# A change to a kernel

A Trainium2 kernel in raw Bass. Each change is traced through the code before it is run; then its result is given, and at the end why.

## The inputs

From the reference program:

~~~python
kernel_name = 'mk_gps_d1_gnn_r8_5b1157'
~~~

The reference program's inputs, by name, type and shape:

~~~text
x: float32 [1250, 768]
src: int32 [40000]
dst: int32 [40000]
edge_type_3: int32 [40000]
L0_gnn_W1: float32 [3, 768, 768]
L0_gnn_q1: float32 [768, 4]
L0_gnn_k1: float32 [768, 4]
L0_gnn_b1: float32 [768]
L0_gnn_W2: float32 [3, 768, 768]
L0_gnn_q2: float32 [768, 1]
L0_gnn_k2: float32 [768, 1]
L0_gnn_b2: float32 [768]
L0_mix_W_qkv: float32 [768, 2304]
L0_mix_b_qkv: float32 [2304]
L0_mix_W_out: float32 [768, 768]
L0_mix_b_out: float32 [768]
L0_ffn_weight_t: int8 [768, 768]
L0_ffn_bias: float32 [768]
~~~

## The kernel

This version passes the check below. Parts that the changes do not touch are left out, as marked.

~~~python
from contextlib import ExitStack
import concourse.bass as bass
from concourse import mybir
F32 = mybir.dt.float32
F16 = mybir.dt.float16
BF16 = mybir.dt.bfloat16
I32 = mybir.dt.int32
I8 = mybir.dt.int8
U16 = mybir.dt.uint16
ALU = mybir.AluOpType
ACT = mybir.ActivationFunctionType
AX = mybir.AxisListType
ds = bass.ds
P = 128
N = 1250
D = 768
E = 40000
R = 3
H = 4
HD = D // H
K6 = D // P
NB = -(-N // P)
NPAD = NB * P
TAIL = N - (NB - 1) * P
WD = 42
WK = WD * R
NW = -(-N // WD)
ND = NW * WD
DB = 3 * WD
NDB = ND // DB
DTAIL = N - (NDB - 1) * DB
ET = 125
# ... lines 33 to 41 left out
NRG = 4
RG = NPAD // NRG
BIG = -1e30
GW = 2 * DB
WN = 21
NWN = ND // WN
KN = WN * R
QN = NB * KN
QH = QN // 2
NTAB = 64
GN = GW // WN
NG = ND // GW
# ... lines 54 to 56 left out
PW = 25
# ... lines 58 to 60 left out
def build(nc, x, src, dst, et, W1, q1, k1, b1, W2, q2, k2, b2, Wqkv, bqkv, Wo, bo, wf, bf, W1t, W2t, out):
    ctx = ExitStack()
    with ctx:
        def sem(name):
            return ctx.enter_context(nc.semaphore(name))
        base = 16512
        used = [base]
# ... lines 68 to 74 left out
        def place(name, shape, dt, offset):
            return nc.alloc_sbuf_tensor_at(name, shape, dt, offset=base + KEEP + -(-offset // 32) * 32)
# ... lines 77 to 81 left out
        neg_w = keep("neg_w", [P, NWN], F32, 4)
        kcol = keep("kcol", [P, NB, R * H], F32, 4)
        kcol_leak = keep("kcol_leak", [P, NB, R * H], F32, 4)
        mkt = keep("mkt", [P, H, NW], F32, 4)
# ... lines 86 to 103 left out
        assert used[0] <= base + KEEP, used
# ... lines 105 to 114 left out
        ev_t = [place(f"ev_t{j}", [P, CW], F32, 166400 + 1536 * j) for j in range(2)]
        ev_m = [place(f"ev_m{j}", [P, CW], F32, 169600 + 1536 * j) for j in range(2)]
        yt_hi = place("yt_hi", [P, K6, NPAD], F16, 98304)
        yt_lo = place("yt_lo", [P, K6, NPAD], F16, 98304 + 15360)
        q_t = [place(f"q_t{j}", [P, RG], F32, 129024 + 1280 * j) for j in range(2)]
        q_m = [place(f"q_m{j}", [P, RG], F32, 131584 + 1280 * j) for j in range(2)]
        kvd = place("kvd", [P, K6, P], F32, 134144)
        spread = place("spread", [2 * K6, K6, P], F32, 137216)
        rden = place("rden", [2 * K6, NPAD], F32, 129024)
        rbc = [place(f"rbc{j}", [P, RG], F32, 140288 + 1280 * j) for j in range(2)]
        yv = [place(f"yv{j}", [P, RG], F32, 142848 + 1280 * j) for j in range(2)]
# ... lines 126 to 131 stand in the diff
        b2_bc0 = place("b2_bc0", [P, D], F32, 173056)
        oh_q = place("oh_q", [P, OHS, QN], F16, 190720)
        oh_p = place("oh_p", [P, OHS, P], F16, 200800)
        cb = [place(f"cb{j}", [P, QN], U16, 185344 + 1280 * j) for j in range(2)]
        cc_ = [place(f"cc{j}", [P, QN], U16, 145408 + 1280 * j) for j in range(2)]
        ev = [place(f"ev{j}", [P, CW], F32, 67584 + 1536 * j) for j in range(2)]
        ev2 = [place(f"ev2_{j}", [P, 2, CW], F16, 67584 + 1536 * j) for j in range(2)]
        hn = [place(f"hn{j}", [P, NDB, CW], F32, 72288 + 15360 * j) for j in range(2)]
        kq2 = place("kq2", [2 * R, NPAD], F32, 82944)
        CT = place("CT", [P, NWN, NB, R, WN], U16, 127008)
        assert 127008 + NWN * QN * 2 <= 202900
        mt = [place(f"mt{j}", [P, NB, WK], BF16, 70656 + 2528 * j) for j in range(2)]
        mb = [place(f"mb{j}", [P, ND], BF16, 86816 + 2560 * j) for j in range(2)]
        kbc = place("kbc", [P, H, ND], F32, 91936)
        tt_junk = [place(f"tt_junk{j}", [P, ND], BF16, 112096 + 2528 * j) for j in range(H // 2)]
# ... lines 147 to 151 left out
        tbc = place("tbc", [P, 3, 2, NTAB], F32, 108864)
        srow = place("srow", [NTAB, 2, NT], F32, 110400)
        wlo = place("wlo", [NTAB, 2], F32, 112960)
        tix = place("tix", [NTAB, 2, NT], F32, 112992)
        ovl = place("ovl", [NTAB, NT], F32, 115552)
        wrk = place("wrk", [NTAB, NT], F32, 116832)
        tab = place("tab", [NTAB, 8], F32, 118112)
        tabi = place("tabi", [NTAB, 4], I32, 118144)
        ltri = place("ltri", [NTAB, NTAB], F32, 118176)
        e_blk = place("e_blk", [P, 3, ET], F32, 118432)
# ... lines 162 to 168 stand in the diff
        mx = place("mx", [32, H, WD], F32, 113376)
        mx2 = place("mx2", [32, H, WD], F32, 114048)
        tq = place("tq", [32, 2, R * H, WD], F32, 114720)
        xrh = [place(f"xrh{j}", [P, R, NB, XH], F32, (72288, 0)[j]) for j in range(2)]
        qbc = [place(f"qbc{j}", [P, 2, ND], F32, 95456 + 10080 * j) for j in range(2)]
        vb = [place(f"vb{j}", [P, ND], F32, 23168 + 5056 * j) for j in range(2)]
        tb = [place(f"tb{j}", [P, ND], F32, 33280 + 5056 * j) for j in range(2)]
        pf = [place(f"pf{j}", [P, ND + 4], F32, 43392 + 5056 * j) for j in range(2)]
        he = place("he", [P, NDB, HD + 1], F32, 53760)
        he_z = place("he_z", [P, NDB, 1], F32, 123296)
# ... lines 179 to 190 left out
        kbc2 = place("kbc2", [P, ND], F32, 101568)
        mb2 = [place(f"mb2_{j}", [P, ND], BF16, 106624 + 2560 * j) for j in range(2)]
        tt_junk2 = [place(f"tt_junk2_{j}", [P, ND], BF16, 111744 + 2560 * j) for j in range(2)]
        qr2 = place("qr2", [32, R, WD], F32, 116864)
        mr2 = place("mr2", [32, 1, WK], F32, 117376)
        al_2 = place("al_2", [32, R, 1, WD], F32, 117888)
        al2_2 = place("al2_2", [32, R, 1, WD], F32, 118400)
        mx_2 = place("mx_2", [32, 1, WD], F32, 118912)
        mx2_2 = place("mx2_2", [32, 1, WD], F32, 119104)
        tq2 = place("tq2", [32, 2, R, WD], F32, 119296)
# ... lines 201 to 208 left out
        ps = ctx.enter_context(nc.psum_tensor("ps", [P, 8, 512], F32))
# ... lines 210 to 216 left out
        kq_d = scratch("kq_d", (2 * R * H, NPAD), F32)
        kq2_d = scratch("kq2_d", (2 * R, NPAD), F32)
        mb_d = scratch("mb_d", (NW, WK, ND), BF16)
        ct_d = scratch("ct_d", (P, NWN, QN), U16)
        tab_d = scratch("tab_d", (1, 4 * NTAB), I32)
        tq_d = scratch("tq_d", (2, R * H, ND), F32)
        tq2_d = scratch("tq2_d", (2, R, ND), F32)
        h_d = scratch("h_d", (ND, D), F32)
        y_d = scratch("y_d", (ND, D), F32)
# ... lines 226 to 246 left out
        g_free = sem("g_free")
# ... lines 248 to 261 left out
        y_v = sem("y_v")
# ... lines 263 to 265 left out
        acc_out = sem("acc_out")
# ... lines 267 to 272 left out
        kc_done = sem("kc_done")
        kc_free = sem("kc_free")
        kl_done = sem("kl_done")
        kr_done = sem("kr_done")
        kr_out = sem("kr_out")
        kq_st = sem("kq_st")
        e_in = sem("e_in")
        e_step = sem("e_step")
        e_const = sem("e_const")
        e_tr = sem("e_tr")
        e_row = sem("e_row")
# ... lines 284 to 290 stand in the diff
        oh_free = sem("oh_free")
        ct_cnt = sem("ct_cnt")
        ct_ev = sem("ct_ev")
        ct_out = [sem(f"ct_out{j}") for j in range(2)]
        ct_in = [sem(f"ct_in{j}") for j in range(2)]
        mt_done = sem("mt_done")
        mt_tr = sem("mt_tr")
        mb_done = sem("mb_done")
        mb_out = [sem(f"mb_out{j}") for j in range(2)]
        mk_step = sem("mk_step")
        qr_in = sem("qr_in")
        t_tr = sem("t_tr")
        t_step = sem("t_step")
        tq_st = sem("tq_st")
# ... lines 305 to 350 left out
        def weights_free(eng, c):
            if c < C_Q:
                eng.wait_ge(g_done, NB * (c + 1))
            elif c < C_O:
                eng.wait_ge(q_done, 3 * NRG * (c - C_Q + 1))
# ... lines 356 to 358 left out
        def w1_segments():
            out, p = [], 0
            while p < NW // 2:
                def chunk(w):
                    return 2 * w // NB if w < PW else None
                q = p + 1
                while q < NW // 2 and q not in (1, NW // 2 - 1) and (chunk(2 * q), chunk(2 * q + 1)) == (chunk(2 * p), chunk(2 * p + 1)):
# ... lines 366 to 369 left out
        def window(eng, w, with_tile0=True):
            tile0 = eng.value_load(tabrow[0:1, ds(4 * w, 1)], min_val=0, max_val=NP - 3) if with_tile0 else None
            count = eng.value_load(tabrow[0:1, ds(4 * w + 1, 1)], min_val=3, max_val=NP)
            first = eng.value_load(tabrow[0:1, ds(4 * w + 2, 1)], min_val=0, max_val=NWN * NP)
            return tile0, count, first
        W_K, W_V, W_Q, W_A = 0, 2 * (NB // 2), 6 * (NB // 2), 6 * (NB // 2) + 2 * K6 + 1
        def att_window(n):
            return W_A + n - n // 4 if n % 4 != 3 and W_A + n - n // 4 < NWN else None
# ... lines 378 to 380 left out
        def load_windows(sp, w0, w1, which):
            sp.dma_start(CT[:, w0:w1, :, :, :].rearrange("p w a r d -> p (w a r d)"),
                         ct_d[:, w0:w1, :].rearrange("p w n -> p (w n)")).then_inc(ct_in[which], 16)
        def splittable(p1):
            return min(2 * R, min(4 * p1, 2 * PW) // NB + 2)
        def store_xr(sp, m, i, j):
            r, h0 = m // 2, m % 2 * 2
            sp.dma_start(xr_d[h0:h0 + 2, r, ds(i, 1), :, :].rearrange("h o p n -> p (o h) n"),
                         ev[j][:, :].rearrange("p (h n) -> p h n", h=2)).then_inc(ev_out[j], 16)
# ... lines 390 to 396 left out
        def load_table(sp, i):
            sp.dma_start(qbc[i % 2][:, :, :], tq_d[:, i % R * H + i // R, :].unsqueeze(0).to_broadcast([P, 2, ND])).then_inc(qb_in[i % 2], 16)
# ... lines 399 to 401 left out
        def store_h(sp, h, parts=(0, 1)):
# ... lines 403 to 412 left out
        def load_q2(sp, g):
            sp.dma_start(qb2[g % 2][:, :, :, :].rearrange("p s r d -> p (s r) d"),
                         tq2_d[:, :, g * GW:(g + 1) * GW].rearrange("s r d -> (s r) d").unsqueeze(0).to_broadcast([P, 2 * R, GW])
# ... lines 416 to 424 left out
        def store_out(sp, b):
            rows = DB if b < NDB - 1 else DTAIL
            sp.wait_ge(f_out, 2 * b + 2)
            sp.dma_start(out[b * DB:b * DB + rows, :], fx[0:rows, b, :]).then_inc(fo_st, 16)
        block = ctx.enter_context(nc.Block())
        @block.sync
        def _(sp):
            for a, arr in enumerate((src, dst, et)):
                rows = arr.rearrange("(t e) -> t e", e=ET)
                sp.dma_start(e_int[:, 0:2, a, :], rows[0:2 * P, :].rearrange("(c p) e -> p c e", p=P)).then_inc(e_in, 16)
                sp.dma_start(e_int[0:NT - 2 * P, 2, a, :], rows[2 * P:NT, :]).then_inc(e_in, 16)
# ... lines 436 to 438 left out
            sp.dma_start(bk_bc[:, :], bqkv[D:3 * D].unsqueeze(0).to_broadcast([P, 2 * D])).then_inc(bias_in, 16)
            sp.dma_start(bq_col[:, :], bqkv[0:D].rearrange("(k p) -> p k", p=P), allow_slow_non_contiguous=True).then_inc(bias_in, 16)
            sp.dma_start(bsum[:, :], bo.unsqueeze(0).to_broadcast([P, D])).then_inc(bias_in, 16)
            sp.dma_start(b2_bc0[:, :], b2.unsqueeze(0).to_broadcast([P, D])).then_inc(bias_in, 16)
# ... lines 443 to 455 left out
            for c in range(2):
                if c == 1:
                    chunk_load(4)
                with sp.Fori(0, NB // 2) as ii:
                    store_window(sp, W_K + c * (NB // 2) + ii, cb, 0)
            for c in range(2):
                chunk_load(5 + c)
                with sp.Fori(0, NB // 2) as ii:
# ... lines 464 to 488 left out
            for n in range(K6 * NRG):
                if att_window(n) is not None:
                    store_window(sp, att_window(n), cc_, (att_window(n) - W_A) % 2)
                if n % 2 and WT_TILES // 2 + 9 + n // 2 < WT_TILES:
                    wq_load(WT_TILES // 2 + 9 + n // 2)
            sp.wait_ge(kr_out, NRG)
            sp.dma_start(kq_d[:, :], kq[:, :]).then_inc(kq_st, 16)
            for m in range(2):
                weights_load(sp, m)
            sp.wait_ge(kq_st, 16)
# ... lines 499 to 519 stand in the diff
            for p0, p1, chunk in w1_segments():
                with sp.Fori(p0, p1) as wi:
                    for jw in range(2):
                        w = 2 * wi + jw
                        sp.wait_ge(mb_done, w + 3)
                        sp.dma_start(mb_d[ds(w, 1), :, :].rearrange("o p n -> (o p) n"), mb[jw][0:WK, :]).then_inc(mb_out[jw], 16)
                        if chunk[jw] is not None:
                            for j in range(2):
                                sp.wait_ge(g_free, 6 * NB + 2 * w + j + 3)
                                store_xr(sp, chunk[jw], 2 * w + j - NB * chunk[jw], j)
# ... lines 530 to 552 stand in the diff
            for h in range(H):
                if h >= 2:
                    sp.wait_ge(mm_done, (h - 1) * R * NB + 2)
                loads = ((1,), (), (2,), (3,))[h]
                for r in range(R):
                    i = h * R + r
                    if i >= 2:
                        sp.wait_ge(x_done, (i - 1) * NB)
                        sp.wait_ge(y_exp, (i - 1) * NB)
                    if i >= 1:
                        load_table(sp, i)
# ... lines 564 to 578 left out
            sp.wait_ge(kr_out, 2 * NRG)
            sp.dma_start(kq2_d[:, :], kq2[:, :]).then_inc(kq2_st, 16)
            sp.wait_ge(kq2_st, 16)
            for u in range(2):
                for r in range(R):
                    sp.dma_start(kbc2[u * KN + r * WN:u * KN + (r + 1) * WN, :],
                                 kq2_d[R + r, 0:ND].unsqueeze(0).to_broadcast([WN, ND])).then_inc(k2_in, 16)
            sp.dma_start(qr2[0:NW, :, :], kq2_d[0:R, 0:ND].rearrange("a (w d) -> w a d", d=WD)).then_inc(q2_in, 16)
# ... lines 587 to 590 left out
            for m in range(2 * R):
# ... lines 592 to 597 left out
                with sp.Fori(0, NB // 2) as ii:
                    if M2_0 <= m < M2_0 + 3:
                        for jw in range(2):
                            w = 2 * (NB // 2 * (m - M2_0) + ii) + jw
                            sp.wait_ge(mk2_step, 2 * w + 1)
                            sp.dma_start(mb2[jw][0:WK, :], mb_d[ds(w, 1), :, :].rearrange("o p n -> (o p) n")).then_inc(mb_in[jw], 16)
                    for j in range(2):
                        sp.wait_ge(g_free, (12 + m) * NB + 2 * ii + j + 3)
                        store_x2(sp, m, 2 * ii + j, j)
                if m == 2 * R - 2:
                    sp.wait_ge(t_step, 28)
                    sp.dma_start(tq2_d.rearrange("s a (w d) -> w (s a) d", d=WD), tq2[0:NW, :, :, :].rearrange("w s a d -> w (s a) d")).then_inc(tq_st, 16)
                    sp.wait_ge(tq_st, 32)
# ... lines 611 to 633 left out
            sp.dma_start(bf_bc[:, :], bf.unsqueeze(0).to_broadcast([P, D])).then_inc(wf_in, 16)
# ... lines 635 to 638 left out
        def _(pool):
# ... lines 640 to 648 left out
            pool.affine_select(out=ident[:, :], in_=ident[:, :], compare_op=ALU.not_equal, fill=1.0, base=0,
                               pattern=[[-1, P]], channel_multiplier=1).then_inc(consts_done, 1)
            pool.wait_ge(consts_done, 3)
            pool.tensor_copy(ident16[:, :], ident[:, :]).then_inc(consts_done, 1)
            pool.iota(wlo[:, :], [[KN - 1, 2]], base=0, channel_multiplier=KN, allow_small_or_imprecise_dtypes=True)
            pool.iota(tix[:, 0, :].rearrange("p (t u) -> p t u", u=2), [[1, NP], [0, 2]], base=1, channel_multiplier=0, allow_small_or_imprecise_dtypes=True)
            pool.iota(tix[:, 1, :].rearrange("p (t u) -> p t u", u=2), [[1, NP], [0, 2]], base=1000, channel_multiplier=0, allow_small_or_imprecise_dtypes=True)
            pool.affine_select(out=ltri[:, :], in_=ones[0:NTAB, 0:NTAB], compare_op=ALU.is_gt, fill=0.0, base=0,
                               pattern=[[1, NTAB]], channel_multiplier=-1).then_inc(e_const, 1)
            pool.iota(patf[:, :].rearrange("p (a r d) -> p a r d", a=NB, r=R), [[A_STEP, NB], [1, R], [R, WN]], base=0, channel_multiplier=0,
                      allow_small_or_imprecise_dtypes=True)
            pool.iota(iota_l[:, :], [[1, P]], base=0, channel_multiplier=0, allow_small_or_imprecise_dtypes=True)
            pool.iota(neg_w[:, :], [[-KN, NWN]], base=0, channel_multiplier=0, allow_small_or_imprecise_dtypes=True)
# ... lines 662 to 667 left out
            def rstd_part(j, n, mean_var, out, rows=P):
                pool.wait_ge(mv_done, n + 1)
                pool.tensor_tensor(vare[0:rows, j, :], mean_var[0:rows, 1:2], cst[0:rows, 0:1], ALU.add).then_inc(vare_done, 1)
                pool.wait_ge(vare_done, n + 1)
                pool.tensor_tensor(out[0:rows, :], vare[0:rows, j, :], cst[0:rows, 1:2], ALU.pow).then_inc(rstd_done, 1)
            with pool.Fori(0, NB // 2) as ii:
# ... lines 674 to 681 left out
            with pool.Fori(0, NB) as i:
                pool.tensor_tensor(sub(X, i), sub(X, i), bsum[:, :], ALU.add).then_inc(xb_done, 1)
            w_lo_part(2)
            w_lo_part(3)
            w_lo_part(4)
            w_lo_part(5)
            w_lo_part(6)
            w_lo_part(7)
            for n in range(K6 * NRG):
                g, p6 = n // K6, n % K6
# ... lines 692 to 697 stand in the diff
                w_lo_part(C_X + m)
            pool.wait_ge(g_done, 12 * NB)
            for j in range(2):
                pool.memset(xrh[j][:, :, :, HD:HD + 1].rearrange("p r b o -> p (r b) o"), 1.0)
                pool.memset(pf[j][:, ND:ND + 4], 0.0).then_inc(one_done, 1)
            pool.wait_ge(mm_done, H * R * NB + 2)
            pool.memset(xt_hi[:, :, ND:NPAD], 0.0)
            pool.memset(xt_lo[:, :, ND:NPAD], 0.0).then_inc(pad_done, 1)
            pool.wait_ge(h_st, 32 * H)
            for m in range(2 * R):
                w_lo_part(C_2 + m)
            pool.wait_ge(tq_st, 32)
# ... lines 710 to 716 left out
            for g in range(NG):
                for r in range(R):
                    with pool.Fori(0, NB // 2) as ss:
# ... lines 720 to 734 left out
        def _(act):
            def w_hi_part(c):
# ... lines 737 to 739 left out
                act.activation(w_hi[c % 2][:, :, :], wst[c % 2][:, :, :], ACT.Copy).then_inc(w_hi_done, 1)
            w_hi_part(0)
            w_hi_part(1)
            with act.Fori(0, NB // 2) as ii:
                for j in range(2):
                    for hf in range(2):
                        n = 2 * (2 * ii + j) + hf
                        act.wait_ge(tr_done, n + 1)
                        act.activation(xt_hi[:, 3 * hf:3 * hf + 3, ds((2 * ii + j) * P, P)],
                                       ps[:, 2 * j + hf, 0:3 * P].rearrange("p (k n) -> p k n", k=3), ACT.Copy).then_inc(th_done, 1)
# ... lines 750 to 752 left out
            def window_out(w, bank, stage, u, stored):
                act.wait_ge(ct_cnt, w + 1)
                act.wait_ge(ct_out[u], 16 * stored + 16)
                act.activation(stage[u][:, :].rearrange("p (q n) -> p q n", q=2), ps[:, bank:bank + 2, 0:QH], ACT.Copy).then_inc(ct_ev, 1)
            for c in range(2):
                with act.Fori(0, NB // 2) as ii:
                    for j in range(2):
                        n = c * NB + 2 * ii + j
                        act.wait_ge(g_free, n + 3)
# ... lines 762 to 769 left out
            for c in range(2):
                with act.Fori(0, NB // 2) as ii:
# ... lines 772 to 775 left out
            for c in range(2):
                with act.Fori(0, 3) as fb:
                    window_out(W_Q + 2 * (3 * c + fb), 6, cc_, 0, 20 + 3 * c + fb)
                    for g in range(NRG):
                        n = (3 * c + fb) * NRG + g
# ... lines 781 to 787 left out
            def y_hi_part(n):
                g, p6 = n // K6, n % K6
                act.wait_ge(y_v, n + 1)
                act.activation(yt_hi[:, p6, g * RG:(g + 1) * RG], yv[n % 2][:, :], ACT.Copy).then_inc(y_hi, 1)
# ... lines 792 to 796 left out
            for n in range(K6 * NRG):
                att_out(n - 1)
                act.wait_ge(y_done, n + 1)
                if n >= 2:
                    act.wait_ge(y_v, n - 1)
                act.activation(rbc[n % 2][:, :], ps[:, 2 + n % 2, 0:RG], ACT.Copy).then_inc(rbc_done, 1)
                if n >= 1:
                    y_hi_part(n - 1)
            y_hi_part(K6 * NRG - 1)
            act.wait_ge(wt_used, WT_TILES)
            act.activation(wqk_hi[:, :, :], ps[:, 4, 0:K6 * 2 * R * H].rearrange("p (k n) -> p k n", k=K6), ACT.Copy).then_inc(wqk_step, 1)
            act.activation(wqk2_hi[:, :, :], ps[:, 5, 0:K6 * 2 * R].rearrange("p (k n) -> p k n", k=K6), ACT.Copy).then_inc(wqk_step, 1)
            for g in range(NRG):
                act.wait_ge(kr_done, g + 1)
                act.activation(kq[:, g * RG:(g + 1) * RG], ps[0:2 * R * H, g, 0:RG], ACT.Copy).then_inc(kr_out, 1)
            act.wait_ge(kc_free, 1)
            act.activation(kcol_leak[:, :, :], kcol[:, :, :], ACT.Copy, scale=0.2).then_inc(kl_done, 1)
            act.sem_inc(ev_out[0], 16)
            act.sem_inc(ev_out[1], 16)
            act.sem_inc(mb_out[0], 16)
            act.sem_inc(mb_out[1], 16)
            act.sem_inc(mb_done, 2)
# ... lines 819 to 827 stand in the diff
                act.activation(ev[j][:, :], ps[:, 6 + j, 0:CW], ACT.Copy).then_inc(g_free, 1)
            def mask(w, jw):
                act.wait_ge(mt_tr, w + 1)
                act.activation(mt[jw][:, :, :].rearrange("p a (u k) -> p u a k", u=2),
                               CT[:, ds(2 * w, 2), :, :, :].rearrange("p u a r d -> p u a (r d)"),
                               ACT.Relu, bias=cst[:, 3:4], scale=BIG).then_inc(mt_done, 1)
            split = 2
            mask(0, 0)
            for p0, p1, chunk in w1_segments():
                with act.Fori(p0, p1) as wi:
                    for jw in range(2):
                        w = 2 * wi + jw
                        after = p1 < NW // 2 or jw == 0
# ... lines 841 to 843 left out
                        act.activation(mb[jw][0:WK, :], psb[0:WK, 1024 * (4 - 2 * jw):1024 * (4 - 2 * jw) + ND], ACT.Copy).then_inc(mb_done, 1)
# ... lines 845 to 852 left out
            with act.Fori(PW, PW + NB // 2) as v:
# ... lines 854 to 867 left out
            def head_sums(h):
# ... lines 869 to 871 left out
                for b0, b1 in PARTS:
                    act.activation(he[0:DB, b0:b1, :].rearrange("p (a b) n -> p a (b n)", b=2), ps[0:DB, b0 // 2:b1 // 2, 0:2 * (HD + 1)],
                                   ACT.Copy).then_inc(he_done, 1)
# ... lines 875 to 884 left out
            for h in range(H):
                for r in range(R):
                    i = h * R + r
                    act.wait_ge(qb_in[i % 2], 16 * (i // 2 + 1))
                    if h >= 1 and r == 0:
                        pair(i, 0)
                        pair(i, 1, h - 1)
                        with act.Fori(2, NB // 2) as ss:
# ... lines 893 to 898 left out
                    else:
                        with act.Fori(0, NB // 2) as ss:
                            pair(i, ss)
            head_sums(H - 1)
            def ht_hi(hf):
                for b in range(NDB):
                    n = hf * NDB + b
                    act.wait_ge(tr_done, 2 * NB + n + 1)
                    act.activation(xt_hi[:, 3 * hf:3 * hf + 3, b * DB:(b + 1) * DB],
                                   ps[:, n % 4, 0:3 * DB].rearrange("p (k n) -> p k n", k=3), ACT.Copy).then_inc(th_done, 1)
# ... lines 909 to 913 left out
            for g in range(NRG):
                act.wait_ge(kr_done, NRG + g + 1)
                act.activation(kq2[:, g * RG:(g + 1) * RG], ps[0:2 * R, g, 0:RG], ACT.Copy).then_inc(kr_out, 1)
            act.wait_ge(kc_free, 2)
            act.activation(kcol_leak[:, :, 0:R], kcol[:, :, 0:R], ACT.Copy, scale=0.2).then_inc(kl_done, 1)
            w_hi_part(C_2 + 1)
            for m in range(2 * R):
                with act.Fori(0, NB // 2) as ii:
                    for j in range(2):
# ... lines 923 to 925 left out
                        act.activation(ev2[j][:, 1, :], ps[:, 6 + j, 0:CW], ACT.Copy).then_inc(xr_hi, 1)
                if m + 2 < 2 * R:
                    w_hi_part(C_2 + m + 2)
            def exponentials2(g, r, ss):
# ... lines 930 to 933 left out
                for j in range(2):
                    act.wait_ge(p_done, n + j + 3)
                    act.wait_ge(mm_done, n + j + 1)
                    act.activation(ph2[j][:, 0:GW], p2[j][:, :], ACT.Copy).then_inc(phi_done, 1)
# ... lines 938 to 940 left out
            for g in range(NG):
                for r in range(R):
                    if g < NG - 1 or r < 2:
                        with act.Fori(0, NB // 2) as ss:
                            exponentials2(g, r, ss)
                    else:
                        for ss in range(NB // 2):
                            exponentials2(g, r, ss)
                            if 1 <= ss <= 3:
                                act.wait_ge(wf_in, 32)
                                k2 = slice(2 * ss - 2, 2 * ss)
                                act.activation(wf16[:, k2, :], wf8[:, k2, :].bitcast(I8), ACT.Copy).then_inc(wf_done, 1)
                            for b in quantised_in(ss):
                                quantised(b)
            def transposed(b):
# ... lines 956 to 958 left out
                act.activation(fqt[b % 2][:, :, 0:DB], ps16[:, b % 2, 0:K6 * DB].rearrange("p (k n) -> p k n", k=K6), ACT.Copy).then_inc(f_cp, 1)
# ... lines 960 to 966 left out
        def _(dve):
            dve.sem_inc(tl_done, 4)
            dve.sem_inc(g_free, 2)
# ... lines 970 to 981 left out
            for c, rows in enumerate((P, P, rest)):
                for m, op in enumerate((ALU.min, ALU.max)):
                    last = dve.tensor_reduce(tmm[0:rows, c, m:m + 1], e_key[0:rows, c, :], AX.X, op)
# ... lines 985 to 987 left out
            for c, rows in enumerate((P, P, rest)):
                for m in range(2):
                    last = dve.tensor_scalar(tbc[0:rows, c, m, :], ones[0:rows, 0:NTAB], tmm[0:rows, c, m:m + 1], None, ALU.mult)
            last.then_inc(e_step, 1)
            edges = ((P, slice(0, 2)), (rest, slice(2, 3)))
            for rows, c in edges:
                last = dve.tensor_scalar(e_blk[0:rows, c, :], e_flt[0:rows, c, 0, :], 1.0 / P, -(P - 1) / (2.0 * P), ALU.mult, ALU.add)
            last.then_inc(blk_done, 1)
            dve.wait_ge(blk_done, 1)
            for rows, c in edges:
                last = dve.tensor_scalar(e_blk[0:rows, c, :], e_blk[0:rows, c, :], MAGIC, None, ALU.add)
            last.then_inc(blk_done, 1)
            dve.wait_ge(blk_done, 2)
            for rows, c in edges:
                last = dve.tensor_scalar(e_blk[0:rows, c, :], e_blk[0:rows, c, :], MAGIC, float(A_STEP), ALU.subtract, ALU.mult)
            last.then_inc(blk_done, 1)
            dve.wait_ge(blk_done, 3)
            for rows, c in edges:
                dve.tensor_tensor(e_code[0:rows, c, :], e_blk[0:rows, c, :], e_key[0:rows, c, :], ALU.add)
                last = dve.scalar_tensor_tensor(e_lo[0:rows, c, :], e_blk[0:rows, c, :], -float(P) / A_STEP, e_flt[0:rows, c, 0, :], ALU.mult, ALU.add)
# ... lines 1008 to 1038 left out
            def row_stats(src, j, n, mean_var, rows=P):
                for hf in range(2):
                    dve.bn_stats(stat[0:rows, j, hf, :], src[0:rows, hf * CW:(hf + 1) * CW]).then_inc(st_done, 1)
                dve.wait_ge(st_done, 2 * n + 2)
                dve.memset(tick[:, j:j + 1], 0.0)
                dve.bn_aggr(mean_var[0:rows, :], stat[0:rows, j, :, :].rearrange("p a b -> p (a b)")).then_inc(mv_done, 1)
# ... lines 1045 to 1049 left out
            with dve.Fori(0, NB // 2) as ii:
# ... lines 1051 to 1061 left out
            def one_hots(w, tile0, count, first):
                with dve.Fori(0, count) as jj:
# ... lines 1064 to 1078 left out
            for c in range(2):
                with dve.Fori(0, NB // 2) as ii:
                    for j in range(2):
# ... lines 1082 to 1084 left out
                        dve.tensor_tensor(ev_t[j][:, :], ps[:, 6 + j, 0:CW], bk_bc[:, c * CW:(c + 1) * CW], ALU.add).then_inc(g_free, 1)
# ... lines 1086 to 1092 left out
            for c in range(2):
                with dve.Fori(0, NB // 2) as ii:
                    for j in range(2):
# ... lines 1096 to 1098 left out
                        dve.tensor_tensor(sub(V, i)[:, 3 * c:3 * c + 3, 0:P], ps[:, 6 + j, 0:CW].rearrange("p (k n) -> p k n", k=3),
                                          bk_bc[:, D + c * CW:D + (c + 1) * CW].rearrange("p (k n) -> p k n", k=3), ALU.add).then_inc(g_free, 1)
# ... lines 1101 to 1104 left out
            dve.tensor_copy(spread[:, :, :].rearrange("p k (u n) -> p (k u) n", u=2),
                            ident[0:2 * K6, 0:2 * K6].unsqueeze(2).to_broadcast([2 * K6, 2 * K6, P // 2])).then_inc(kvd_done, 1)
# ... lines 1107 to 1117 left out
            for c in range(2):
                with dve.Fori(0, 3) as fb:
                    count_part(W_Q + 2 * (3 * c + fb) + 1)
                    for g in range(NRG):
                        n = (3 * c + fb) * NRG + g
# ... lines 1123 to 1125 left out
                        if g % 2:
                            for g2 in (g - 1, g):
                                n2 = (3 * c + fb) * NRG + g2
# ... lines 1129 to 1132 left out
            for g in range(NRG):
# ... lines 1134 to 1138 left out
            for g in range(NRG):
                if g == 0:
                    invert(0)
                if g + 1 < NRG:
# ... lines 1143 to 1145 left out
                for p6 in range(K6):
# ... lines 1147 to 1149 left out
                    dve.tensor_tensor(yv[n % 2][:, :], ps[:, n % 2, 0:RG], rbc[n % 2][:, :], ALU.mult).then_inc(y_v, 1)
                    if att_window(n) is not None and att_window(n) + 1 < NWN:
                        count_part(att_window(n) + 1)
            dve.wait_ge(wqk_step, 2)
            dve.tensor_tensor(wqk_lo[:, :, :], ps[:, 4, 0:K6 * 2 * R * H].rearrange("p (k n) -> p k n", k=K6), wqk_hi[:, :, :],
                              ALU.subtract).then_inc(wqk_step, 1)
            dve.tensor_tensor(wqk2_lo[:, :, :], ps[:, 5, 0:K6 * 2 * R].rearrange("p (k n) -> p k n", k=K6), wqk2_hi[:, :, :],
                              ALU.subtract).then_inc(wqk_step, 1)
            dve.wait_ge(kc_done, 1)
            dve.tensor_copy(kcol[:, :, :], ps[:, 4, 0:NB * 2 * R * H].rearrange("p (i n) -> p i n", i=NB)[:, :, R * H:2 * R * H]).then_inc(kc_free, 1)
            for c in range(2):
                with dve.Fori(0, NB // 2) as ii:
                    for j in range(2):
                        i = 2 * ii + j
                        dve.wait_ge(g_done, 4 * NB + c * NB + i + 1)
# ... lines 1165 to 1171 stand in the diff
                for h in range(H):
                    if h % 2 == 0:
                        if h:
                            dve.wait_ge(mk_step, 5 * w + 10 + h)
                        dve.memset(tick[:, jw:jw + 1], 0.0)
                    dve.tensor_tensor_reduce(out=tt_junk[h % 2][0:WK, :], in0=kbc[0:WK, h, :], in1=mb[jw][0:WK, :], scale=1.0, scalar=2 * BIG,
                                             op0=ALU.subtract, op1=ALU.max, accum_out=mk4[jw][0:WK, h:h + 1]).then_inc(mk_step, 1)
            def keep_maxima(w, jw):
                dve.wait_ge(mk_step, 5 * w + 14)
                dve.tensor_copy(mkt[0:WK, :, ds(w, 1)].rearrange("p h o -> p (h o)"), mk4[jw][0:WK, :]).then_inc(mk_step, 1)
            with dve.Fori(0, NW // 2) as wi:
# ... lines 1183 to 1185 left out
            def softmax_tables(t0, nh, tr_count, q_sem, q_count, mr, qr, al, al2, mx, mx2, tq):
                dve.wait_ge(t_tr, tr_count)
                dve.tensor_copy(mr[0:NW, :, :], ps[0:NW, 0, 0:nh * WK].rearrange("p (h k) -> p h k", h=nh)).then_inc(t_step, 1)
                dve.wait_ge(q_sem, q_count)
                dve.wait_ge(t_step, t0 + 1)
                qv = qr[0:NW, :, :].rearrange("p (r h) d -> p r h d", r=R)
                for r in range(R):
                    dve.tensor_tensor(al[0:NW, r, :, :].rearrange("p h (u d) -> p h u d", u=2),
                                      mr[0:NW, :, :].rearrange("p h (u r d) -> p h u r d", u=2, r=R)[:, :, :, r, :],
                                      qv[:, r, :, :].rearrange("p h (u d) -> p h u d", u=2), ALU.add).then_inc(t_step, 1)
                dve.wait_ge(t_step, t0 + 4)
                flat = al[0:NW, :, :, :].rearrange("p a b c -> p (a b c)")
                dve.scalar_tensor_tensor(al2[0:NW, :, :, :].rearrange("p a b c -> p (a b c)"), flat, 0.2, flat, ALU.mult, ALU.max).then_inc(t_step, 1)
                dve.wait_ge(t_step, t0 + 5)
                dve.tensor_tensor(mx[0:NW, :, :], al2[0:NW, 0, :, :], al2[0:NW, 1, :, :], ALU.max).then_inc(t_step, 1)
                dve.wait_ge(t_step, t0 + 6)
                dve.tensor_tensor(mx2[0:NW, :, :], mx[0:NW, :, :], al2[0:NW, 2, :, :], ALU.max).then_inc(t_step, 1)
                dve.wait_ge(t_step, t0 + 7)
                dve.scalar_tensor_tensor(mx[0:NW, :, :], mx2[0:NW, :, :], 1e-2 * BIG, mx2[0:NW, :, :], ALU.is_gt, ALU.mult).then_inc(t_step, 1)
                dve.wait_ge(t_step, t0 + 8)
                tv = tq[0:NW, :, :, :].rearrange("p s (r h) d -> p s r h d", r=R)
                for r in range(R):
                    dve.tensor_tensor(tv[:, 0, r, :, :], qv[:, r, :, :], mx[0:NW, :, :], ALU.subtract).then_inc(t_step, 1)
                    dve.scalar_tensor_tensor(tv[:, 1, r, :, :], qv[:, r, :, :], 0.2, mx[0:NW, :, :], ALU.mult, ALU.subtract).then_inc(t_step, 1)
            softmax_tables(0, H, 1, qr_in, 16, mr, qr, al, al2, mx, mx2, tq)
# ... lines 1211 to 1215 left out
            def head_z(h):
                if h == 0:
                    dve.wait_ge(b1_in, 16)
                for q, (b0, b_end) in enumerate(PARTS):
# ... lines 1220 to 1230 left out
            def head_out(h):
                for q, (b0, b1) in enumerate(PARTS):
                    dve.wait_ge(hx_step, 6 * h + 3 * q + 3)
                    dve.scalar_tensor_tensor(he_m[0:DB, b0:b1, :], he_e[0:DB, b0:b1, :], -1.0, he[0:DB, b0:b1, 0:HD], ALU.add, ALU.add).then_inc(hf_done, 1)
            for h in range(H):
                for r in range(R):
                    i = h * R + r
                    with dve.Fori(0, NB // 2) as ss:
# ... lines 1239 to 1244 left out
                        for j in range(2):
                            dve.wait_ge(v_step, n + j + 3)
                            dve.wait_ge(mm_done, n + j + 1)
                            dve.scalar_tensor_tensor(pf[j][:, 0:ND].rearrange("p (w d) -> p w d", d=WN), vb[j][:, :].rearrange("p (w d) -> p w d", d=WN), 2.0,
# ... lines 1249 to 1268 left out
            for m in range(2 * R):
                if m == M2_0:
                    dve.wait_ge(k2_in, 96)
                with dve.Fori(0, NB // 2) as ii:
                    for j in range(2):
                        dve.wait_ge(xr_hi, m * NB + 2 * ii + j + 1)
                        dve.tensor_tensor(ev2[j][:, 0, :], ps[:, 6 + j, 0:CW], ev2[j][:, 1, :], ALU.subtract).then_inc(g_free, 1)
                    if M2_0 <= m < M2_0 + 3:
                        for jw in range(2):
# ... lines 1278 to 1281 left out
                            dve.tensor_tensor_reduce(out=tt_junk2[jw][0:WK, :], in0=kbc2[0:WK, :], in1=mb2[jw][0:WK, :], scale=1.0, scalar=2 * BIG,
                                                     op0=ALU.subtract, op1=ALU.max, accum_out=mk2[jw][0:WK, :]).then_inc(mk2_step, 1)
                            dve.wait_ge(mk2_step, 2 * w + 5)
                            dve.tensor_copy(mkt[0:WK, 0, ds(w, 1)], mk2[jw][0:WK, :]).then_inc(mk2_step, 1)
# ... lines 1286 to 1303 left out
            def weights_part(g, r, ss):
# ... lines 1305 to 1312 left out
                for j in range(2):
                    dve.wait_ge(x_done, n + j + 1)
                    dve.wait_ge(plo_done, n - U2 + j + 1)
                    dve.scalar_tensor_tensor(p2[j][:, :].rearrange("p (w d) -> p w d", d=WN), v2[j][:, :].rearrange("p (w d) -> p w d", d=WN), 2.0,
# ... lines 1317 to 1328 left out
            for g in range(NG):
                dve.wait_ge(q2b_in[g % 2], 16 * (g // 2 + 1))
                for r in range(R):
                    if g < NG - 1 or r == 0:
                        with dve.Fori(0, NB // 2) as ss:
# ... lines 1334 to 1365 left out
        def _(pe):
# ... lines 1367 to 1369 left out
            for c, rows in enumerate((P, P, NT - 2 * P)):
                o = slice(c * P, c * P + rows)
                pe.transpose(ps[0:ET, 4, o], e_code[0:rows, c, :], ident[0:rows, 0:rows])
                pe.transpose(ps[0:ET, 5, o], e_lo[0:rows, c, :], ident[0:rows, 0:rows])
                for m in range(2):
                    last = pe.transpose(ps[0:NTAB, 6 + m, o], tbc[0:rows, c, m, :], ident[0:rows, 0:rows])
# ... lines 1376 to 1379 left out
            with pe.Fori(0, NB // 2) as ii:
# ... lines 1381 to 1397 left out
            def count_window(w, bank, count, first):
# ... lines 1399 to 1411 left out
                with pe.Fori(1, count - 1) as jj:
# ... lines 1413 to 1415 left out
            for c in range(4):
                pe.wait_ge(w_lo_done, c + 1)
                with pe.Fori(0, NB // 2) as ii:
                    for j in range(2):
# ... lines 1420 to 1424 left out
                        pe.wait_ge(g_free, n + 1)
# ... lines 1426 to 1429 left out
            pe.wait_ge(g_free, 4 * NB + 2)
            for p6 in range(K6):
                o = p6 % 3 * (P + 1)
                for b in range(NB):
                    rows = P if b < NB - 1 else TAIL
                    last = pe.matmul(ps[:, 4 + p6 // 3, o:o + P + 1], KF[0:rows, b, p6 * P:(p6 + 1) * P], V[0:rows, b, p6, :],
# ... lines 1436 to 1452 left out
            for c in range(2):
                cc = C_Q + c
                pe.wait_ge(w_lo_done, cc + 1)
                for fb in range(3):
                    wa = W_Q + 2 * (3 * c + fb)
                    of_wa, of_wb = window(pe, wa, False)[1:], window(pe, wa + 1, False)[1:]
                    for k in range(K6):
# ... lines 1460 to 1462 left out
                        for step, (w, t) in enumerate(((w_h, xt_hi), (w_h, xt_lo), (w_l, xt_hi))):
                            for g in range(NRG):
                                n = (3 * c + fb) * NRG + g
# ... lines 1466 to 1481 left out
            pe.wait_ge(q_out, 2 * 3 * NRG + 2)
            for g in range(NRG):
# ... lines 1484 to 1488 left out
            for n in range(K6 * NRG):
                g, p6 = n // K6, n % K6
                if p6 == 0:
                    pe.wait_ge(r_step, NRG + g + 1)
                if n >= 2:
                    pe.wait_ge(y_v, n - 1)
# ... lines 1495 to 1510 left out
            def node_rows(hi, lo, n):
                for g in range(NRG):
                    for k in range(K6):
                        for step, (w, t) in enumerate(((hi, xt_hi), (hi, xt_lo), (lo, xt_hi))):
# ... lines 1515 to 1519 left out
            pe.wait_ge(y_v, K6 * NRG)
            node_rows(wqk_hi, wqk_lo, 2 * R * H)
            pe.wait_ge(y_lo, K6 * NRG + 2)
            pe.wait_ge(ct_ev, NWN + 1)
            for c in range(2):
                cc = C_O + c
                pe.wait_ge(w_lo_done, cc + 1)
                with pe.Fori(0, NB // 2) as ii:
                    for j in range(2):
                        pe.wait_ge(g_free, 4 * NB + c * NB + 2 * ii + j + 1)
                        product(cc, yt_hi, yt_lo, 2 * ii + j, 6 + j).then_inc(g_done, 1)
            def mask_rows(w, jw):
                pe.wait_ge(mt_done, w + 1)
                pe.wait_ge(mb_done, w + 1)
                for a in range(NB):
                    n = min(P, ND - a * P)
                    o = 1024 * (4 - 2 * jw) + a * P
                    last = pe.transpose(psb[0:WK, o:o + n], mt[jw][0:n, a, :], identb[0:n, 0:n])
# ... lines 1538 to 1543 stand in the diff
                    if c is not None:
                        pe.wait_ge(w_lo_done, C_X + c + 1)
                with pe.Fori(p0, p1) as wi:
                    for jw in range(2):
                        w = 2 * wi + jw
                        after = p1 < NW // 2 or jw == 0
                        if chunk[jw] is not None:
                            for j in range(2):
                                pe.wait_ge(g_free, 6 * NB + 2 * w + j + 1)
                                product(C_X + chunk[jw], xt_hi, xt_lo, 2 * w + j - NB * chunk[jw], 6 + j).then_inc(g_done, 1)
                        if after:
                            mask_rows(w + 1, 1 - jw)
            def last_products(v0, v1):
                with pe.Fori(v0, v1) as v:
                    for j in range(2):
# ... lines 1559 to 1570 stand in the diff
                out = [ps[:, b // 2, b % 2 * (HD + 1):(b % 2 + 1) * (HD + 1)] for b in range(NDB)]
                pe.wait_ge(p_done, n + 3)
                for b in range(NDB):
                    mm = pe.matmul(out[b], pf[j][:, b * DB:b * DB + P], x, start=(first and b % 2 == 0), stop=False, skip_group_check=True)
                mm.then_inc(mm_done, 1)
            for h in range(H):
                pe.wait_ge(xrh_in[h % 2], 16 * (h // 2 + 1))
                if h >= 1:
                    pe.wait_ge(he_done, 2 * h)
                for r in range(R):
                    for s in range(2 if r == 0 else 0):
                        unit_products((h * R + r) * NB + s, h, r, s, s, s == 0)
                    with pe.Fori(1 if r == 0 else 0, NB // 2) as ss:
# ... lines 1584 to 1600 left out
            for m in range(2 * R):
                cc = C_2 + m
                pe.wait_ge(w_lo_done, cc + 1)
                with pe.Fori(0, NB // 2) as ii:
                    for j in range(2):
                        pe.wait_ge(g_free, 12 * NB + m * NB + 2 * ii + j + 1)
                        product(cc, xt_hi, xt_lo, 2 * ii + j, 6 + j).then_inc(g_done, 1)
                if m == 2 * R - 2:
                    pe.wait_ge(mk2_step, 2 * NW + 4)
                    pe.wait_ge(kr_out, 2 * NRG)
                    pe.transpose(ps[0:NW, 0, 0:WK], mkt[0:WK, 0, :], ident[0:WK, 0:WK]).then_inc(t_tr, 1)
            pe.wait_ge(one_done, 4)
            pe.wait_ge(t_step, 16)
            def unit_products2(g, r, s, j, first):
                rows = x2[r]
                def cols(a, b):
                    return rows[:, ds(s, 1), a:b].rearrange("p o n -> p (o n)")
# ... lines 1618 to 1625 left out
            for g in range(NG):
                if g >= 2:
                    pe.wait_ge(o_step, 8 * (g - 1))
                if g == 1:
                    pe.wait_ge(g_free, 18 * NB + 2)
                for r in range(R):
# ... lines 1632 to 1639 left out
                    with pe.Fori(1 if r == 0 else 0, NB // 2) as ss:
# ... lines 1641 to 1691 left out
~~~

## The check

Each version is built for the chip and then run in the instruction-level simulator with its race detector on. The run must end, and the outputs must be finite and agree with the reference within bounds. A version can fail by a data race, a semaphore race, a deadlock, NaN or inf, wrong values, a read of memory that it has not written, or a refusal by the build. The simulator fills memory that was never written with NaN and refuses most reads of bytes that still belong to an earlier tile. The race detector takes semaphore waits and drains, with what follows from them, as order. Queue order serves between TensorE's matmuls and transposes, except in the row-tile case below; on another engine it does not order a compute instruction's write after an earlier compute instruction's read, whatever the distance. It also counts as data races, when nothing orders them, two engines on one PSUM bank and 32-partition quadrant, reads included; two matmuls from different row tiles of one tiling mode into one bank and quadrant; and two Pool instructions in which different Q7 cores both read or both write the same 16 partitions, the cores being counted from each operand's start partition. A wait on an engine's compute instruction covers its earlier compute instructions. Most reads of SBUF or PSUM bytes last written under another tensor's name are refused, padding included.

## Change 1, to the kernel above

~~~diff
--- before.py
+++ after.py
@@ -126,6 +126,7 @@
         wt = [place(f"wt{j}", [P, D], F32, 148480 + 3072 * j) for j in range(3)]
         qkn = place("qkn", [P, K6, 2, H], F32, 157696)
         qkn2 = place("qkn2", [P, K6, 2], F32, 157888)
+        sel = place("sel", [2 * R * H, H, 2, R, WN], F32, 134144)
         kq = place("kq", [2 * R * H, NPAD], F32, 129024)
         bk_bc = place("bk_bc", [P, 2 * D], F32, 176128)
         bsum = place("bsum", [P, D], F32, 182272)
@@ -162,7 +163,7 @@
         e_code = place("e_code", [P, 3, ET], F32, 119936)
         e_lo = place("e_lo", [P, 3, ET], F32, 121440)
         patf = place("patf", [P, QN], F32, 122944)
-        qr = place("qr", [32, R * H, WD], F32, 105312)
+        qr = place("qr", [32, R * H, WD], F32, 117184)
         mr = place("mr", [32, H, WK], F32, 107328)
         al = place("al", [32, R, H, WD], F32, 109344)
         al2 = place("al2", [32, R, H, WD], F32, 111360)
@@ -284,7 +285,9 @@
         e_base = sem("e_base")
         tab_st = sem("tab_st")
         tab_in = sem("tab_in")
-        kbc_in = sem("kbc_in")
+        sel_done = sem("sel_done")
+        kb_mm = sem("kb_mm")
+        kb_done = sem("kb_done")
         blk_done = sem("blk_done")
         pat_done = sem("pat_done")
         oh_rdy = sem("oh_rdy")
@@ -499,21 +502,18 @@
             sp.wait_ge(y_lo, K6 * NRG + 2)
             sp.wait_ge(ct_out[0], 16 * 36 + 16)
             sp.wait_ge(ct_out[1], 16 * 24 + 16)
-            for w0 in range(2, NWN, 10):
-                load_windows(sp, w0, min(w0 + 10, NWN), 1)
+            for w0 in range(8, NWN, 13):
+                load_windows(sp, w0, w0 + 13, 1)
             for c in range(2):
                 with sp.Fori(0, NB // 2) as ii:
                     for j in range(2):
                         i = 2 * ii + j
                         sp.wait_ge(g_free, 4 * NB + c * NB + i + 3)
                         sp.dma_start(acc_d[ds(i * P, P), c * CW:(c + 1) * CW], sub(X, i)[:, c * CW:(c + 1) * CW]).then_inc(acc_out, 16)
+            sp.wait_ge(kb_mm, H)
             load_windows(sp, 0, 2, 0)
-            sp.wait_ge(acc_out, 16 * 2 * NB)
-            sp.wait_ge(kl_done, 1)
-            for u in range(2):
-                for r in range(R):
-                    rows = kq_d[R * H + r * H:R * H + (r + 1) * H, 0:ND]
-                    sp.dma_start(kbc[u * KN + r * WN:u * KN + (r + 1) * WN, :, :], rows.unsqueeze(0).to_broadcast([WN, H, ND])).then_inc(kbc_in, 16)
+            load_windows(sp, 2, 8, 1)
+            sp.dma_start(qr[0:NW, :, :], kq_d[0:R * H, 0:ND].rearrange("a (w d) -> w a d", d=WD)).then_inc(qr_in, 16)
             loaded = 4
             for m in range(2, loaded):
                 weights_load(sp, m)
@@ -530,23 +530,24 @@
                 for m in range(loaded, min(2 * R, splittable(p1) + 2)):
                     weights_load(sp, m)
                 loaded = min(2 * R, splittable(p1) + 2)
+            def last_stores(v0, v1):
+                with sp.Fori(v0, v1) as v:
+                    for j in range(2):
+                        sp.wait_ge(g_free, 6 * NB + 2 * v + j + 3)
+                        store_xr(sp, 2 * R - 1, 2 * v + j - NB * (2 * R - 1), j)
+            last_stores(PW, PW + 2)
             for j in range(2):
                 sp.wait_ge(ev_out[j], 16 * PW + 16)
                 sp.wait_ge(mb_out[j], 16 * NW // 2 + 16)
             sp.wait_ge(mk_step, 5 * NW + 10)
             sp.wait_ge(mt_tr, NW + 2)
-            sp.dma_start(qr[0:NW, :, :], kq_d[0:R * H, 0:ND].rearrange("a (w d) -> w a d", d=WD)).then_inc(qr_in, 16)
             load_head(sp, 0)
             sp.wait_ge(t_step, 14)
             sp.dma_start(tq_d.rearrange("s a (w d) -> w (s a) d", d=WD), tq[0:NW, :, :, :].rearrange("w s a d -> w (s a) d")).then_inc(tq_st, 16)
-            for v0, v1 in ((PW, PW + 2), (PW + 2, PW + NB // 2)):
-                with sp.Fori(v0, v1) as v:
-                    for j in range(2):
-                        sp.wait_ge(g_free, 6 * NB + 2 * v + j + 3)
-                        store_xr(sp, 2 * R - 1, 2 * v + j - NB * (2 * R - 1), j)
-                if v0 == PW:
-                    sp.wait_ge(tq_st, 16)
-                    load_table(sp, 0)
+            last_stores(PW + 2, PW + 3)
+            sp.wait_ge(tq_st, 16)
+            load_table(sp, 0)
+            last_stores(PW + 3, PW + NB // 2)
             for j in range(2):
                 sp.wait_ge(ev_out[j], 16 * (PW + NB // 2) + 16)
             sp.dma_start(b1_bc[:, :], b1.unsqueeze(0).to_broadcast([P, D])).then_inc(b1_in, 16)
@@ -692,6 +693,14 @@
                 pool.wait_ge(y_hi, n + 1)
                 pool.tensor_tensor(yt_lo[:, p6, g * RG:(g + 1) * RG], yv[n % 2][:, :], yt_hi[:, p6, g * RG:(g + 1) * RG],
                                    ALU.subtract).then_inc(y_lo, 1)
+            pool.wait_ge(y_v, K6 * NRG)
+            pool.memset(sel[:, :, :, :, :], 0.0).then_inc(sel_done, 1)
+            pool.wait_ge(sel_done, 1)
+            for h in range(H):
+                for u in range(2):
+                    last = pool.affine_select(out=sel[:, h, u, :, :], in_=sel[:, h, u, :, :], compare_op=ALU.not_equal, fill=1.0, base=-(R * H + h),
+                                              pattern=[[-H, R], [0, WN]], channel_multiplier=1)
+            last.then_inc(sel_done, 1)
             w_lo_part(C_X)
             w_lo_part(C_X + 1)
             for m in range(2, 2 * R):
@@ -819,9 +828,13 @@
             act.sem_inc(mt_tr, 2)
             w_hi_part(C_X)
             w_hi_part(C_X + 1)
-            act.wait_ge(acc_out, 16 * 2 * NB)
+            for n, h in enumerate(range(H - 1, -1, -1)):
+                act.wait_ge(kb_mm, n + 1)
+                if n == 2:
+                    act.wait_ge(acc_out, 16 * 2 * NB)
+                act.activation(kbc[0:WK, h, :].rearrange("p (q n) -> p q n", q=3), ps[0:WK, 3 * (n % 2):3 * (n % 2) + 3, 0:ND // 3], ACT.Copy).then_inc(kb_done, 1)
             act.wait_ge(ct_in[0], 16)
-            act.wait_ge(ct_in[1], 16 * 6)
+            act.wait_ge(ct_in[1], 16 * 5)
             def xr_part(n, k, j):
                 act.wait_ge(ev_out[j], 16 * k + 16)
                 act.wait_ge(g_done, 6 * NB + n + 1)
@@ -1165,7 +1178,7 @@
                         dve.tensor_tensor(sub(X, i)[:, c * CW:(c + 1) * CW], ps[:, 6 + j, 0:CW], sub(X, i)[:, c * CW:(c + 1) * CW],
                                           ALU.add).then_inc(g_free, 1)
             dve.sem_inc(mk_step, 10)
-            dve.wait_ge(kbc_in, 96)
+            dve.wait_ge(kb_done, H)
             def maxima(w, jw):
                 dve.wait_ge(mb_done, w + 3)
                 dve.wait_ge(mk_step, 5 * w + 10)
@@ -1538,6 +1551,15 @@
                 last.then_inc(mt_tr, 1)
             pe.wait_ge(kc_free, 1)
             pe.wait_ge(kr_out, NRG)
+            pe.wait_ge(sel_done, 2)
+            for n, h in enumerate(range(H - 1, -1, -1)):
+                if n >= 2:
+                    pe.wait_ge(kb_done, n - 1)
+                for q in range(3):
+                    last = pe.matmul(ps[0:WK, 3 * (n % 2) + q, 0:ND // 3], sel[:, h, :, :, :].rearrange("p u r d -> p (u r d)"),
+                                     kq[:, q * ND // 3:(q + 1) * ND // 3], start=True, stop=True)
+                last.then_inc(kb_mm, 1)
+            pe.wait_ge(kb_done, H)
             mask_rows(0, 0)
             for p0, p1, chunk in w1_segments():
                 for c in chunk:
@@ -1559,12 +1581,12 @@
                         pe.wait_ge(g_free, 6 * NB + 2 * v + j + 1)
                         product(C_X + 2 * R - 1, xt_hi, xt_lo, 2 * v + j - NB * (2 * R - 1), 6 + j).then_inc(g_done, 1)
             pe.wait_ge(w_lo_done, C_X + 2 * R)
-            last_products(PW, PW + 1)
+            last_products(PW, PW + 2)
             pe.wait_ge(mk_step, 5 * NW + 10)
             for h in range(H):
                 last = pe.transpose(ps[0:NW, 0, h * WK:(h + 1) * WK], mkt[0:WK, h, :], ident[0:WK, 0:WK])
             last.then_inc(t_tr, 1)
-            last_products(PW + 1, PW + NB // 2)
+            last_products(PW + 2, PW + NB // 2)
             pe.wait_ge(one_done, 2)
             def unit_products(n, h, r, s, j, first):
                 x = xrh[h % 2][:, r, :, :][:, ds(s, 1), :].rearrange("p o n -> p (o n)")
~~~

### Trace

1. The hunks in the diff's order.
- `sel`, F32 `[24,4,2,3,21]`, 2016 bytes at 134144.
- `qr` moves from 105312 to 117184.
- `kbc_in` goes; `sel_done`, `kb_mm`, `kb_done` come.
- SP: windows 8..59 in four loads, then after `kb_mm` H windows 0..1, 2..7 and `qr`; the `kbc` DMAs and the `kl_done` wait go.
- SP: the final stores are cut into `last_stores`; the old `qr` load goes.
- Pool builds `sel`.
- ACT copies PSUM banks 0..5 to `kbc`; the `ct_in[1]` wait becomes 80.
- DVE waits `kb_done`.
- PE makes 12 matmuls into banks 0..5.
- PE issues two last-product trips before the `mkt` transposes, not one.

2. Are the window counts right? `range(8, 60, 13)` gives 8, 21, 34, 47, ending at 60: four loads. With `load_windows(sp, 2, 8, 1)` there are five, so 80 is right. `ct_in[0]` still gets one. Closed.

3. Does an early window load hit `kq` or `sel`? Window w starts at 127008+1260w. Window 8 starts at 137088; `kq` is 129024..134144 and `sel` is 134144..136160. Windows 1 to 7 overlap them, and load only after `sp.wait_ge(kb_mm, H)`, when all twelve matmuls have read both. `yt_lo`, up to 129024, was read by PE products in front of those matmuls. Closed.

4. Is `sel` placed over live data? `kvd` is 134144..137216. Pool waits `y_v` 24; DVE's `yv` products use the PE results that read `kvd`, so those reads are over. Other buffers in omitted lines cannot be checked.

5. Are the `sel` values right? The condition is k - (12+h) - 4r != 0, else fill 1.0. So column u*63+r*21+d picks row 12+4r+h. The removed DMA copied row `R * H + r * H + h` to partition `u * KN + r * WN + i`, which agrees. The memset is separated from the selects by `pool.wait_ge(sel_done, 1)`; the eight selects touch disjoint columns and each has the same cores on input and output. PE waits for 2, which covers all. Closed.

6. Are the matmuls legal? Both operands are F32 with K=24 from partition 0; M=126; N=420, under one bank's 512. Slices 0, 420, 840 to 1260 lie in `kq`'s 1280 columns, and `kr_out` NRG covers their writes. Banks 0..3 were freed by ACT's `kq` copies, banks 4 and 5 by `kc_free` and the earlier DVE reads. n=2 waits `kb_done` 1, n=3 waits 2. `mask_rows(0, 0)` writes banks 4 and 5 only after `kb_done` 4. ACT reads one triple while PE writes the other, so the bank collision rule of the Trainium skill's PSUM page is kept. Closed.

7. Does ACT overwrite live bytes with `kbc`? Head h starts at 91936+5040h: h=3 at 107056, h=2 at 102016, h=1 at 96976. Heads 3 and 2 lie over `yt_hi` (98304..113664), whose PE readers precede `kb_mm`. Heads 1 and 0 reach below 98304, and come after `acc_out` 320. Each copy covers 3*420=1260 columns. Closed as far as printed; the place of X is left out.

8. Is there a cycle? PE needs `kb_done` 1 and 2 for n=2 and 3, and ACT posts these before it waits `acc_out`. SP issues the `acc_d` stores before it waits `kb_mm` 4. Those stores need DVE adds of products issued before the new matmuls. No cycle.

9. Do the final stores deadlock? SP's last trip of `last_stores(PW, PW+2)` is v=26, j=1: it waits `g_free` 60+52+1+3=116, the ACT copy of product v=26. PE now issues v=25 and 26 before it waits `mk_step`. For PE at v=26 the wait is `g_free` 113 and 114, given by copies at v=25... with the initial 2 that means copies at v=25 are needed for 115 and 116.

10. Correction to step 9: counting the initial 2 and copies 0..51 (through v=25) gives 60+2+52=114, which is exactly PE's need at v=26; copies of v=26 then give 116 for SP. It closes. The `ev_out` wait at 16*PW+16 has higher increments behind it, but ACT's copy n waits for the earlier store first, by `act.wait_ge(ev_out[j], 16 * k + 16)`; the argument for k on these trips is left out.

11. Is `qr` at 117184 free? Its size is 12*42*4=2016 bytes, so 117184..119200. `tt_junk[1]` is 114624..117144, below. `yt_lo` is dead after `kb_mm`. `tq` is `[32, 2, 12, 42]` F32 at 114720: 2*12*42*4=4032 bytes, ending at 118752. So `tq` and `qr` share 117184..118752 on the same partitions 0..29. Before, `qr` was 105312..107328, clear of `tq`.

12. Are both live at once? `softmax_tables` ends with, per r,
`dve.tensor_tensor(tv[:, 0, r, :, :], qv[:, r, :, :], mx[...], ALU.subtract)` and
`dve.scalar_tensor_tensor(tv[:, 1, r, :, :], qv[:, r, :, :], 0.2, ...)`.
The second half of `tq` starts at 116736, and each r takes 672 bytes.
- r=0: `tv[:, 1, 0]` writes 116736..117408, that is `qr` bytes 0..224. The instruction in front, `tv[:, 0, 0]`, reads `qr` 0..672.
- r=1: `tv[:, 1, 1]` writes `qr` 224..896; `tv[:, 0, 1]` has just read 672..1344, and r=0 read 224..672.
- r=2: `tv[:, 1, 2]` writes `qr` 896..1568; earlier instructions read 896..1344 (r=1) and 1344..2016 (r=2).

13. Do the values survive in order? Each write trails the reads: r=1 reads from 672 while writes had reached 224; r=2 reads from 1344 while writes had reached 896. Inside one instruction the output is 448 bytes below the input or lower. No later read meets overwritten `qr` bytes, so neither a foreign-name read nor wrong numbers are expected in sequential execution.

14. Is the write after read ordered? The last wait is `dve.wait_ge(t_step, t0 + 8)`, before the r loop. It covers the `al` reads of `qr`, but none of the six table instructions. They increment `t_step`, but no wait stands between them. The check says a non-TensorE queue does not order a compute instruction's write after an earlier compute instruction's read. So `tv[:, 0, 0]` reading 117184..117408 and `tv[:, 1, 0]` writing it are unordered, on every schedule.

15. The other inputs of this phase: `mr` 107328..109344, `al` to 111360, `al2` to 113376, `mx` 113376 and `mx2` 114048..114720 do not touch `qr`. The `qr` DMA comes before `qr_in` 16, which DVE waits for.

16. Weighing. The selector matmul, its banks, the window split and the store reshuffle all close on printed waits. The fault is the new place of `qr`: 1568 bytes of it are `tq`, and the table loop overwrites bytes that preceding Vector instructions read, with no wait. This is certain on every schedule, and nothing earlier was found to fail. The forecast is a data race in SBUF between `qr` reads and `tq` writes on the Vector engine.

Verdict before the run: it fails with a data race (chance of passing: 4 in 100).

### Result

The version failed with a data race.

~~~text
RaceCondition: Single-core race (core 0)
WRITE(tq_163) without proper synchronization with prior op READ(qr_157) which is DVE instruction #1522, but this WRITE is only synchronized with DVE instructions through #1520.
Prior Instruction I-8298 : DVE TensorScalarPtr out=[dt.float32@tq_163_set+504:[[1008, 30], [1, 168]]] in=[dt.float32@qr_157_set:[[504, 30], [1, 168]], 0.2, dt.float32@mx_161_set:[[168, 30], [1, 168]]] op0=AluOpType.mult reverse0=False op1=AluOpType.subtract reverse1=False apply_transpose=False is_tensor_scalar_addr=False is_scalar_tensor_tensor=True is_tensor_tensor_scan=False negate_second_output=False  update:S[t_step]++1
Current Instruction I-8300 : DVE TensorScalarPtr out=[dt.float32@tq_163_set+672:[[1008, 30], [1, 168]]] in=[dt.float32@qr_157_set+168:[[504, 30], [1, 168]], 0.2, dt.float32@mx_161_set:[[168, 30], [1, 168]]] op0=AluOpType.mult reverse0=False op1=AluOpType.subtract reverse1=False apply_transpose=False is_tensor_scalar_addr=False is_scalar_tensor_tensor=True is_tensor_tensor_scan=False negate_second_output=False  update:S[t_step]++1
~~~

## Trying a fix

Steps 11 to 14 found this. I-8300 is the r=1 `tv[:, 1, r]` write; I-8298, DVE #1522, is the r=0 one, still reading `qr`. Sync reaches only #1520. A wait must order each second-half write after earlier table reads; unlike a new place, it rests on printed lines.

~~~diff
--- before.py
+++ after.py
@@ -1220,4 +1220,5 @@
                 for r in range(R):
                     dve.tensor_tensor(tv[:, 0, r, :, :], qv[:, r, :, :], mx[0:NW, :, :], ALU.subtract).then_inc(t_step, 1)
+                    dve.wait_ge(t_step, t0 + 9 + 2 * r)
                     dve.scalar_tensor_tensor(tv[:, 1, r, :, :], qv[:, r, :, :], 0.2, mx[0:NW, :, :], ALU.mult, ALU.subtract).then_inc(t_step, 1)
             softmax_tables(0, H, 1, qr_in, 16, mr, qr, al, al2, mx, mx2, tq)
~~~

The first table instruction of trip r brings `t_step` to t0 + 9 + 2r, so the wait is always met and covers every earlier `qr` read. First-half writes end at 116736, below `qr`. No later read meets overwritten bytes, and counts stay at 14 and 28. The remaining overlap lies inside one instruction, whose writes trail its reads by 448 bytes. Left-out lines, or a fault hidden until now, are the main risk. Chance of passing: 82 in 100.

The patched version passed the check.

The run confirms that the three waits close the race and that the counts still let the kernel end; the patched version was not run on a chip. The patch cures the fault and keeps the whole change. It also adds three waits to the second `softmax_tables` call, which stands in left-out lines. They order nothing that is needed there if that call takes `qr2` and `tq2`, which share no bytes. The `qr` placement is another place to mend.

## Why change 1 failed

The deciding rule is the check's: outside TensorE, queue order does not order a compute instruction's write after an earlier compute instruction's read. Before the change, the same loop needed no wait, because `qr` at 105312..107328 was clear of `tq`.

On a chip, if the instructions run strictly one after another, the values survive. The Trainium skill's PSUM page calls the VectorE queue strict FIFO. Its Vector engine page measures stale data for a read after a write, which is a different case, so harm from this write after a read remains unclear.

The trace in hindsight. Steps 11, 12 and 14 decided it: the shared bytes, the ranges per r, and no wait after `t0 + 8`.

Step 14 illustrates the fault with `tv[:, 0, 0]` reading and `tv[:, 1, 0]` writing. The message reports another pair, which step 12's ranges include ("r=0 read 224..672"). No message names step 14's pair; the added wait orders both.

Step 9 is false in "copies at v=25 are needed for 115 and 116". Copies through v=25 give 60+2+52=114, and those of v=26 give 116. Step 10 corrects this.

Steps 4, 7 and 10 left doubts on omitted lines: other buffers under `sel`, the place of X, and k for the last stores. The patched version keeps all of these and passes the simulator check.

To carry over. When a buffer is moved to a new fixed offset, compare its byte range with everything that is written while it may still be read, the outputs of its own readers included. If a later write shares bytes with it, look for a wait or a drain that orders each read before that write, even when both are on one queue of an engine other than TensorE.
